# A change to a kernel

A Trainium2 kernel in raw Bass. Each change is traced through the code before it is run; then its result is given, and at the end why.

## The inputs

From the reference program:

~~~python
kernel_name = 'mk_hybrid_d1_jaxref_r8_a5a37f'
~~~

The reference program's inputs, by name, type and shape:

~~~text
L0_attn_a_x: float32 [4, 1024, 128]
L0_attn_a_cos: float32 [256, 128]
L0_attn_a_sin: float32 [256, 128]
L0_attn_a_Wq: float32 [128, 1024]
L0_attn_a_Wk: float32 [128, 3072]
L0_attn_a_Wv: float32 [128, 3072]
L0_attn_a_Wb: float32 [128, 24]
L0_attn_a_Wa: float32 [128, 8]
L0_attn_a_A_log: float32 [8]
L0_attn_a_dt_bias: float32 [8]
L0_attn_a_conv_q: float32 [1024, 4]
L0_attn_a_conv_k: float32 [3072, 4]
L0_attn_a_conv_v: float32 [3072, 4]
L0_attn_a_Wg: float32 [128, 1024]
L0_attn_a_rms_weight: float32 [128]
L0_attn_a_Wo: float32 [1024, 128]
L0_attn_b_ln_g: float32 [128]
L0_attn_b_ln_b: float32 [128]
L0_attn_b_Wx: float32 [128, 128]
L0_attn_b_Ww: float32 [128, 128]
L0_attn_b_bw: float32 [128]
L0_attn_b_Wk: float32 [128, 128]
L0_attn_b_Wv: float32 [128, 128]
L0_attn_b_Wr: float32 [128, 128]
L0_attn_b_Wo: float32 [128, 128]
L0_ffn_router_W: float32 [128, 15]
L0_ffn_router_b: float32 [15]
L0_ffn_sW1: float32 [128, 128]
L0_ffn_sb1: float32 [128]
L0_ffn_sW2: float32 [128, 128]
L0_ffn_sb2: float32 [128]
L0_ffn_eW1: float32 [15, 128, 128]
L0_ffn_eb1: float32 [15, 128]
L0_ffn_eW2: float32 [15, 128, 128]
L0_ffn_eb2: float32 [15, 128]
~~~

## The kernel

This version passes the check below. Parts that the changes do not touch are left out, as marked.

~~~python
import math
from contextlib import ExitStack
import numpy as np
import concourse.bass as bass
from concourse import mybir
F32 = mybir.dt.float32
BF16 = mybir.dt.bfloat16
ALU = mybir.AluOpType
ACT = mybir.ActivationFunctionType
AX = mybir.AxisListType
B, T, D = 4, 1024, 128
NTOK = B * T
NH, NHH, TAPS = 8, 3, 4
TC = 32
R = NHH * TC
NCC = 2
SPAN = NCC * TC
U = B * NCC
KSTEPS = T // SPAN
PAD = TAPS - 1
HU = U // 2
TILE = 512
NT = NTOK // TILE
E_N, TOPK = 15, 3
# ... lines 25 to 31 stand in the diff
    c = {
        "c_ident": np.eye(128, dtype=np.float32),
# ... lines 34 to 40 stand in the diff
    }
    a = np.arange(128)
    s, t = a[:, None] % 32, np.arange(32)[None, :]
    bm = [(s == t).astype(np.float32)]
    for l in range(5):
        h = 1 << l
        bm.append(((s // (2 * h) == t // (2 * h)) & (s // h < t // h)).astype(np.float32))
# ... lines 48 to 50 left out
def semaphores(nc, ctx):
    held = []
    def sem(name):
        held.append(nc.alloc_semaphore(name))
        return held[-1]
    def end():
        nc.clear_and_free_semaphores(held)
# ... lines 58 to 96 stand in the diff
        xo = ctx.enter_context(nc.sbuf_tensor("xout", [128, NTOK // 128, D], F32))
        ps = [ctx.enter_context(nc.psum_tensor(f"st{i}", [128, TILE], F32)) for i in range(4)]
        turned, kept, stored = (new_sem(n) for n in ("st_turned", "st_kept", "st_stored"))
        block = ctx.enter_context(nc.Block())
        dst = g.dram["out"].rearrange("b t d -> (b t) d").rearrange("(j p) d -> p j d", p=128)
        @block.tensor
        def _(pe):
            for i in range(NT):
                if i >= 4:
                    pe.wait_ge(kept, i - 3)
                for a in range(4):
                    o = TILE * (i % 2) + 128 * a
                    last = nc.tensor.transpose(ps[i % 4][:, 128 * a:128 * a + 128], g.xT[:, i // 2, o:o + 128], g.ident[:, :])
                last.then_inc(turned, 1)
        @block.scalar
        def _(act):
            for i in range(NT):
                act.wait_ge(turned, i + 1)
                nc.scalar.activation(xo[:, 4 * i:4 * i + 4, :], ps[i % 4][:, :].rearrange("p (a d) -> p a d", a=4), ACT.Copy).then_inc(kept, 1)
        @block.sync
        def _(sp):
            for q in range(4):
                sp.wait_ge(kept, 2 * q + 2)
                sp.dma_start(dst[:, 8 * q:8 * q + 8, :], xo[:, 8 * q:8 * q + 8, :]).then_inc(stored, 16)
            sp.wait_ge(stored, 64)
def layernorm(nc, g, tag, src, affine=None, fetch=None, fetched=None):
    QUARTER = TILE // 4
    EPS = 1e-5
    root_scale, root_bias = (1.0, EPS) if affine is None else (1.0 + EPS, EPS * EPS)
    with ExitStack() as ctx:
        new_sem = semaphores(nc, ctx)
        sb = lambda n, s: ctx.enter_context(nc.sbuf_tensor(tag + n, s, F32))
        pb = lambda n: [ctx.enter_context(nc.psum_tensor(f"{tag}{n}{i}", [128, TILE], F32)) for i in range(2)]
        cen, var, rep = pb("cen"), pb("var"), pb("rep")
        xc = sb("xc", [128, 4, TILE])
        sq = sb("sq", [128, 2, TILE])
        rs = sb("rs", [128, 4, QUARTER])
        eps = sb("eps", [128, 1])
        centred, squared, copied, varied, rooted, inverted, spread, scaled, normed, eps_ready = (
            new_sem(tag + n) for n in ("centred", "squared", "copied", "varied", "rooted", "inverted", "spread", "scaled", "normed", "eps_ready"))
        block = ctx.enter_context(nc.Block())
        if fetch is not None:
            @block.sync
            def _(sp):
                fetch(sp)
        @block.tensor
        def _(pe):
            def centre(i):
                if i >= 2:
                    pe.wait_ge(copied, i - 1)
                nc.tensor.matmul(cen[i % 2][:, :], g.centre[:, :], src(i), start=True, stop=True).then_inc(centred, 1)
# ... lines 148 to 171 left out
        def _(act):
            def take(i):
                act.wait_ge(centred, i + 1)
                if i >= 2:
                    act.wait_ge(varied, i - 1)
                nc.scalar.activation(sq[:, i % 2, :], cen[i % 2][:, :], ACT.Square).then_inc(squared, 1)
                if i >= 4:
                    act.wait_ge(scaled, i - 3)
                nc.scalar.activation(xc[:, i % 4, :], cen[i % 2][:, :], ACT.Copy).then_inc(copied, 1)
            def root(i):
                act.wait_ge(varied, i + 1)
                if i >= 4:
                    act.wait_ge(spread, i - 3)
                nc.scalar.activation(rs[:, i % 4, :], var[i % 2][:, 0:QUARTER], ACT.Sqrt, scale=root_scale, bias=eps[:, :]).then_inc(rooted, 1)
            act.wait_ge(eps_ready, 1)
            take(0)
            take(1)
            for i in range(NT):
                root(i)
                if i + 2 < NT:
                    take(i + 2)
        @block.vector
        def _(dve):
            def invert(i):
                dve.wait_ge(rooted, i + 1)
                nc.vector.reciprocal(rs[:, i % 4, :], rs[:, i % 4, :]).then_inc(inverted, 1)
            def norm(i):
                dve.wait_ge(spread, i + 1)
                dve.wait_ge(copied, i + 1)
                dst = g.xn[:, i // 2, PAD + TILE * (i % 2):PAD + TILE * (i % 2 + 1)]
                if affine is None:
                    nc.vector.tensor_tensor(dst, rep[i % 2][:, :], xc[:, i % 4, :], ALU.mult).then_inc(scaled, 1)
                else:
                    nc.vector.tensor_tensor(xc[:, i % 4, :], rep[i % 2][:, :], xc[:, i % 4, :], ALU.mult).then_inc(normed, 1)
                    dve.wait_ge(normed, i + 1)
                    nc.vector.tensor_scalar(dst, xc[:, i % 4, :], affine[0], affine[1], ALU.mult, ALU.add).then_inc(scaled, 1)
            nc.vector.memset(eps[:, :], root_bias).then_inc(eps_ready, 1)
            invert(0)
            if fetched is not None:
                dve.wait_ge(*fetched)
            for i in range(NT):
                if i + 1 < NT:
                    invert(i + 1)
                norm(i)
# ... lines 216 to 249 stand in the diff
                sp.dma_start(bd[:, :, NC * b:NC * (b + 1)], bsig[TC * b:TC * (b + 1), :, :]).then_inc(b_out, 16)
            sp.wait_ge(b_out, 16 * B)
# ... lines 252 to 347 stand in the diff
    NQ = NS // GROUP
    BACK = 2 * GROUP + 3
    RING = BACK + 5
    SETS = 4
    BLK = R // NHH
    with ExitStack() as ctx:
# ... lines 354 to 361 stand in the diff
        kq = two("kq", [128, U, 128])
        kqgA = two("kqgA", [128, U, 128])
        conv_k, conv_v = sb("conv_k", [128, 4, B, SPAN]), sb("conv_v", [128, NHH, B, SPAN])
# ... lines 365 to 367 left out
        recA = two("recA", [128, U * 128 + U * TC])
# ... lines 369 to 372 left out
        At, X = two("At", [R, BLK, BLK]), two("X", [R, BLK, BLK])
# ... lines 374 to 376 left out
        apkB, Dd = two("apkB", [64, U, 64]), two("Dd", [64, U, 64])
        Yf = two("Yf", [R, U, R])
        Zt = sb("Zt", [R, U, 64])
# ... lines 380 to 382 left out
        S, Sg = two("S", [128, B, 128]), sb("Sg", [128, B, 128])
# ... lines 384 to 388 left out
        pb = lambda n, s: ctx.enter_context(nc.psum_tensor(n, s, F32))
        PP, TG = [pb(f"PP{i}", [128, TILE]) for i in range(2)], pb("TG", [128, U, 128])
# ... lines 391 to 398 left out
        ev = new_sem
        per_c = lambda n: [ev(f"{n}{c}") for c in range(NCC)]
# ... lines 401 to 403 left out
        ktr_mm, ksum_ev, kr_ev, gram_mm, ap_ev, vtr_mm, vr_ev = (per_c(n) for n in ("ktr_mm", "ksum_ready", "kr_ready", "gram_mm", "ap_ready", "vtr_mm", "vr_ready"))
        ss_ev, rinv_ev, step_ev, es_ev, rk_ev = (ev(n) for n in ("ss_ready", "rinv_ready", "step_ready", "es_ready", "rk_ready"))
        zm_mm, zev_ev, wm_mm, w12_ev, m3_mm, yev_ev = (ev(n) for n in ("zm_mm", "z_ready", "wm_mm", "w12_ready", "m3_mm", "y_ready"))
        ks_mm, rhs_ev, w_mm, wev_ev, sr_mm, o_mm, sg_ev, sup_ev, mo_ev = (
            per_c(n) for n in ("ks_mm", "rhs_ready", "w_mm", "w_ready", "s_mm", "o_mm", "sg_ready", "state_ready", "osum_ready"))
        fs_ev, fo_ev, osb_ev, ot_mm, og_ev, out_mm, acc_ev = (ev(n) for n in ("osum_eps_ready", "oscale_ready", "o_ready", "ot_mm", "og_ready", "out_mm", "acc_ready"))
        tm_ev, sub_ev, xinit_ev, xt_ev = (ev(n) for n in ("tm_ready", "sub_ready", "x_zeroed", "xt_ready"))
# ... lines 411 to 417 stand in the diff
            return 0 <= n < NS
        def last_of(n):
            return min(n, NS - 1)
        def slot(n):
            return (n // KSTEPS) % SETS * KSTEPS + n % KSTEPS
# ... lines 423 to 429 left out
        def half(t, hf):
# ... lines 431 to 434 left out
        COST = [0.4 + 0.0041 * (BLK - 1 - j) * (j + 1) for j in range(BLK - 1)]
# ... lines 436 to 442 left out
        def sub_steps(k, spot):
            cells, at = GROUP * SPOTS, k * SPOTS + spot
            total, acc, found = sum(COST), 0.0, []
            for j, c in enumerate(COST):
                if min(cells - 1, int(acc / total * cells)) == at:
                    found.append(j)
                acc += c
            return found
# ... lines 451 to 467 stand in the diff
                need(sp, vsilu_ev, KSTEPS * (h - 1) - 1)
                need(sp, out_mm, KSTEPS * (h - 1) - 1)
                sp.dma_start(wv[h % 2][:, :, :], cols("Wv", 3, h)).then_inc(ld_wv[h % 2], 16)
                sp.dma_start(tv[h % 2][:, :, :], taps("conv_v", h)).then_inc(ld_wv[h % 2], 16)
                sp.dma_start(wg[h % 2][:, :], g.dram["Wg"][:, 128 * h:128 * (h + 1)]).then_inc(ld_wv[h % 2], 16)
                sp.dma_start(wo[h % 2][:, :], g.dram["Wo"][128 * h:128 * (h + 1), :]).then_inc(ld_wv[h % 2], 16)
            def dec_load(N):
                if not live(N):
                    return
# ... lines 477 to 483 stand in the diff
                    return
                need(sp, kqg_ev, N)
                sp.dma_start(kqg_d[slot(N)], kqgA[N % 2][:, :, :].rearrange("p u x -> p (u x)")).then_inc(st_kqg[N % 2], 16)
# ... lines 487 to 523 left out
            def y_load(N):
# ... lines 525 to 529 left out
                for b in range(NHH):
                    o = slice(BLK * b, BLK * (b + 1))
                    sp.dma_start(Yf[N % 2][o, :, o], y_d[q, lanes(N, b)].rearrange("u c r -> c u r")).then_inc(ld_y[N % 2], 16)
# ... lines 533 to 540 left out
            def x_store(q, k):
# ... lines 542 to 544 left out
                sp.dma_start(x_d[q], X[q % 2][:, :, :]).then_inc(st_x[q % 2], 16)
                need(sp, xt_ev, q)
                sp.dma_start(y_d[q], At[q % 2][:, :, :]).then_inc(st_y[q % 2], 16)
            def weights(n, k):
                if k == 8:
# ... lines 550 to 556 stand in the diff
                x_store(*group_at(f, 2 * GROUP + 1))
                rec_load(c)
                da_load(c + 1)
                weights(*divmod(f, KSTEPS))
# ... lines 561 to 566 left out
        def _(pool):
            def x_zero(q, k):
# ... lines 569 to 573 left out
                nc.gpsimd.memset(X[q % 2][:, :, :], 0.0).then_inc(xinit_ev, 1)
# ... lines 575 to 612 left out
            def rk_(N):
# ... lines 614 to 617 left out
                nc.gpsimd.tensor_tensor(rk[:, N % RING, :], ss[0:R, :], g.half[0:R, :], ALU.pow).then_inc(rk_ev, 1)
            def subst(q, k, spots):
                if q is None:
                    return
                for j in (j for spot in spots for j in sub_steps(k, spot)):
# ... lines 623 to 627 left out
                    rows, cols = BLK - 1 - j, j + 1
                    sh = [R, rows, cols]
                    t = tmp[:, 0:rows * cols].rearrange("p (r c) -> p r c", r=rows)
                    nc.gpsimd.tensor_tensor(t, At[q % 2][:, j, j + 1:].unsqueeze(2).broadcast_to(sh), X[q % 2][:, j, 0:cols].unsqueeze(1).broadcast_to(sh), ALU.mult).then_inc(tm_ev, 1)
# ... lines 632 to 637 stand in the diff
                fo_(r - 1)
                kqg(f - 1)
# ... lines 640 to 645 left out
        def _(act):
# ... lines 647 to 678 left out
            def tap0(N, name):
# ... lines 680 to 682 left out
                src = PP[i % 2][:, 0:B * (PAD + SPAN)].rearrange("p (b t) -> p b t", b=B)
# ... lines 684 to 778 left out
        def _(dve):
# ... lines 780 to 828 left out
            def tap_of(N, name, j):
                i, x = TILES[name], N // KSTEPS % 2
                src = PP[i % 2][:, 0:B * (PAD + SPAN)].rearrange("p (b t) -> p b t", b=B)
# ... lines 832 to 851 left out
            def ap(N, hf):
                if not live(N):
                    return
                need(dve, gram_mm[hf], N)
                if N >= 2:
                    dve.wait_ge(st_ap[N % 2], 4 * uses(N - 2))
                nc.vector.tensor_tensor(half(apkA[N % 2][:, :, :], hf).rearrange("p u (t i) -> p u t i", i=NHH),
                                        gram_bank(N, hf)[0:R, :, 0:R].rearrange("p u (t i) -> p u t i", i=NHH),
                                        half(es[:, :, :], hf).unsqueeze(3).broadcast_to([R, HU, TC, NHH]), ALU.mult)
                dst = half(recA[N % 2][0:R, U * 128:].rearrange("p (u n) -> p u n", n=TC), hf)
                nc.vector.tensor_tensor(dst, gram_bank(N, hf)[0:R, :, R:128], half(es[:, :, :], hf), ALU.mult).then_inc(ap_ev[hf], 1)
            def vr(N, hf):
# ... lines 864 to 867 left out
                nc.vector.tensor_tensor(half(vrow[N % 2][:, :, :], hf), half(TG[0:R, :, :], hf), half(rk[:, N % RING, :], hf).unsqueeze(2).broadcast_to([R, HU, 128]), ALU.mult).then_inc(vr_ev[hf], 1)
            def osb_(N):
# ... lines 870 to 873 left out
                nc.vector.tensor_tensor(osb[:, :, :], o_ps, fo[:, :].unsqueeze(2).broadcast_to([128, NCC, 128]), ALU.mult).then_inc(osb_ev, 1)
            def og_(N):
# ... lines 876 to 880 left out
                nc.vector.scalar_tensor_tensor(og[:, :], ot_ps, rmsw[:, :], gate[N % 2][:, :, :, :].rearrange("p c b t -> p (c b t)"), ALU.mult, ALU.mult).then_inc(og_ev, 1)
            def acc_(N):
                if not live(N):
                    return
                need(dve, out_mm, N)
# ... lines 886 to 896 stand in the diff
                tap1(c, "v0")
                osb_(r - 1)
# ... lines 899 to 933 left out
        def _(pe):
            mm = nc.tensor.matmul
# ... lines 936 to 1123 left out
def normed_mixture(nc, g, tag):
    NE = E_N + 1
    QUARTER = TILE // 4
    DEEP = 4
    GROUPS = [(0, 4), (4, 8), (8, 12), (12, E_N)]
    with ExitStack() as ctx:
        new_sem = semaphores(nc, ctx)
        sb = lambda n, s: ctx.enter_context(nc.sbuf_tensor(tag + n, s, F32))
        pb = lambda n: ctx.enter_context(nc.psum_tensor(tag + n, [128, TILE], F32))
        sem = lambda n: new_sem(tag + n)
# ... lines 1134 to 1138 left out
        sq = sb("sq", [128, 2, TILE])
        rs = sb("rs", [128, 4, QUARTER])
# ... lines 1141 to 1149 left out
        gates = [sb(f"gates{i}", [128, E_N, TILE]) for i in range(2)]
# ... lines 1151 to 1153 left out
        py = [pb(f"py{i}") for i in range(2)]
        pl, pt = pb("pl"), pb("pt")
        cen, var, rep = ph[0:2], ph[2:4], py
        centred, squared, copied, varied, rooted, inverted, spread, scaled, eps_ready = (
            sem(n) for n in ("centred", "squared", "copied", "varied", "rooted", "inverted", "spread", "scaled", "eps_ready"))
        h_mm, relu, hs_ev, y_mm = (per_e(n) for n in ("h_mm", "relu", "scaled_h", "y_mm"))
        lt_mm, lt_ev, tr_mm, mx_ev, sub_ev, exp_ev, den_ev, rden_ev, p_ev, top_ev, topf_ev, m_ev, cw_ev, ct_mm, ct_ev, acc_ev = (
            sem(n) for n in ("lt_mm", "lt_ready", "tr_mm", "max_ready", "sub_ready", "exp_ready", "den_ready", "rden_ready", "p_ready",
                             "top_ready", "top3_ready", "match_ready", "cw_ready", "ct_mm", "cwt_ready", "acc_ready"))
        zeroed, router_in, w1_in, w2_in, gates_out = (sem(n) for n in ("zeroed", "router_in", "w1_in", "w2_in", "gates_out"))
        gates_in = [[sem(f"gates_in{p}_{k}") for k in range(len(GROUPS))] for p in range(2)]
        block = ctx.enter_context(nc.Block())
# ... lines 1166 to 1169 left out
        def _(sp):
            sp.wait_ge(zeroed, 1)
            sp.dma_start(rw[:, 0:E_N], d["router_W"], allow_slow_non_contiguous=True).then_inc(router_in, 16)
            sp.dma_start(rb[0:E_N, :], d["router_b"].unsqueeze(1), allow_slow_non_contiguous=True).then_inc(router_in, 16)
            sp.dma_start(w1[:, 0:E_N, :], d["eW1"].rearrange("e d h -> d e h")).then_inc(w1_in, 16)
            sp.dma_start(w1[:, E_N, :], d["sW1"]).then_inc(w1_in, 16)
            sp.dma_start(b1[:, 0:E_N], d["eb1"].rearrange("e h -> h e"), allow_slow_non_contiguous=True).then_inc(w1_in, 16)
            sp.dma_start(b1[:, E_N:NE], d["sb1"].unsqueeze(1), allow_slow_non_contiguous=True).then_inc(w1_in, 16)
            sp.dma_start(w2[:, 0:E_N, :], d["eW2"].rearrange("e d h -> d e h")).then_inc(w2_in, 16)
            sp.dma_start(w2[:, E_N, :], d["sW2"]).then_inc(w2_in, 16)
            sp.dma_start(b2[0:E_N, :], d["eb2"]).then_inc(w2_in, 16)
            sp.dma_start(b2[E_N:NE, :], d["sb2"].unsqueeze(0)).then_inc(w2_in, 16)
            for n in range(NT):
                sp.wait_ge(ct_ev, n + 1)
                sp.dma_start(gates_d[n % 2], cwt[n % 2][0:E_N, :]).then_inc(gates_out, 16)
                sp.wait_ge(gates_out, 16 * (n + 1))
                need(sp, hs_ev[E_N - 1], n - 2)
                for k, (a, b) in enumerate(GROUPS):
                    sp.dma_start(gates[n % 2][:, a:b, :], gates_d[n % 2, a:b].partition_broadcast(128)).then_inc(gates_in[n % 2][k], 16)
# ... lines 1189 to 1191 left out
            def centre(i):
                need(pe, copied, i - 2)
                mm(cen[i % 2][:, :], g.centre[:, :], x_of(i), start=True, stop=True).then_inc(centred, 1)
# ... lines 1195 to 1319 left out
            def norm(i):
                dve.wait_ge(spread, i + 1)
                dve.wait_ge(copied, i + 1)
                nc.vector.tensor_tensor(xn_of(i), rep[i % 2][:, :], xc[:, i % 4, :], ALU.mult).then_inc(scaled, 1)
# ... lines 1324 to 1399 left out
def decay_attention(nc, g):
    NG = NTOK // 128
    NGB = NG // B
    LV = 7
    MASKED = 6
    with ExitStack() as ctx:
        new_sem = semaphores(nc, ctx)
        sb = lambda n, s: ctx.enter_context(nc.sbuf_tensor("b_" + n, s, F32))
        sem = lambda n: new_sem("b_" + n)
# ... lines 1409 to 1416 left out
        loaded, gain_in = sem("loaded"), sem("gain_in")
# ... lines 1418 to 1420 left out
        def fetch(sp):
            sp.dma_start(gain[:, 0:1], d["b_ln_g"].unsqueeze(1)).then_inc(gain_in, 16)
            sp.dma_start(gain[:, 1:2], d["b_ln_b"].unsqueeze(1)).then_inc(gain_in, 16)
            for dst, src in loads:
                sp.dma_start(dst, src).then_inc(loaded, 16)
        layernorm(nc, g, "ln2", lambda i: g.xT[:, i // 2, TILE * (i % 2):TILE * (i % 2 + 1)],
                  affine=(gain[:, 0:1], gain[:, 1:2]), fetch=fetch, fetched=(gain_in, 32))
        P = sb("P", [128, NG, 2, 128])
        kBr = sb("kBr", [128, NG, 128])
        z1 = sb("z1", [128, 2, TILE])
        S = sb("S", [128, 2, B, 128])
        uS = sb("uS", [128, 2, B, 128])
        oT = sb("oT", [128, 2, B, 128])
        pair = [ctx.enter_context(nc.psum_tensor(f"b_pair{i}", [128, 2, TILE], F32)) for i in range(4)]
        bank = [pair[i // 2][:, i % 2, :] for i in range(8)]
        mm = nc.tensor.matmul
        zx, zx_ev, z_mm, f_ev, k_mm, k_ev, r_mm, r_ev, v_mm, v_ev, nb_ev = (
            sem(n) for n in ("zx", "zx_ready", "z_mm", "f_ready", "k_mm", "k_ready", "r_mm", "r_ready", "v_mm", "v_ready", "neg_bias"))
        p_mm, p_ev, far_ev, up_ev, t_ev, cleared, spread_ev = (
            sem(n) for n in ("p_mm", "p_ready", "far_ready", "up_ready", "rk_updated", "p_cleared", "p_spread"))
        kt_mm, kt_ev, u_mm, u_ev, s_ev, a_mm, o_ev, y_mm, y_ev, z_ev = (
            sem(n) for n in ("kt_mm", "kt_ready", "u_mm", "u_ready", "s_ready", "a_mm", "o_ready", "y_mm", "y_ready", "s_zero"))
# ... lines 1443 to 1446 left out
        before = {n: max((m for m in range(n) if pair_of(m) == pair_of(n)), default=None) for n in range(NP)}
        far_no = {key: NEAR + i for i, key in enumerate(FAR)}
        block = ctx.enter_context(nc.Block())
# ... lines 1450 to 1464 left out
        for kind, x in steps():
# ... lines 1466 to 1468 left out
        def _(pe):
# ... lines 1470 to 1510 left out
            def far(l, b):
# ... lines 1512 to 1514 left out
                H = 1 << (l - 1)
# ... lines 1516 to 1570 left out
        def _(act):
# ... lines 1572 to 1579 left out
            def far(l, b):
                n = far_no[l, b]
                H = 1 << (l - 1)
                act.wait_ge(p_mm, n + 1)
                for c in range(0, 128, 2 * H):
                    src = pair[pair_of(n)][c:c + H, :, 0:H * NGB].rearrange("p h (q t) -> p h q t", t=H)
                    dst = P[c:c + H, b * NGB:(b + 1) * NGB, :, c + H:c + 2 * H].rearrange("p q h t -> p h q t")
# ... lines 1587 to 1612 left out
        def _(pool):
            nc.gpsimd.memset(P[:, :, :, :], 0.0).then_inc(cleared, 1)
        @block.vector
        def _(dve):
# ... lines 1617 to 1621 left out
            def near(l, b):
                n = near_no[l, b]
                dve.wait_ge(p_mm, n + 1)
                dst = Pc[:, b * NGB:(b + 1) * NGB, :, :].rearrange("p q h t -> p h q t")
                src = pair[pair_of(n)][:, :, 0:32 * NGB].rearrange("p h (q t) -> p h q t", t=32)
# ... lines 1627 to 1663 left out
            def add(n):
# ... lines 1665 to 1667 left out
            for n in range(NGB):
                if n + 1 < NGB:
# ... lines 1670 to 1678 left out
                    last.then_inc(s_ev, 1)
# ... lines 1680 to 1685 left out
def build(nc, dram, phases="abcd"):
    with ExitStack() as ctx:
        sb = lambda n, s, dt=F32: ctx.enter_context(nc.sbuf_tensor(n, s, dt))
        g = Shared()
        g.dram = dram
        g.xT = sb("xT", [128, B, T])
        g.xn = sb("xn", [128, B, PAD + T])
        g.ident = sb("ident", [128, 128])
# ... lines 1694 to 1728 stand in the diff
        normed_mixture(nc, g, "f2")
        store_rows(nc, g)
def kernel(**inputs):
# ... lines 1732 to 1734 left out
    arrays, dram = {}, {}
    named = [(s, np.ascontiguousarray(inputs[n])) for s, n in INS] + list(constants().items())
    for name, a in named:
        arrays[f"in_{name}_dram"] = a
        dram[name] = nc.dram_tensor(f"in_{name}_dram", a.shape, mybir.dt.from_np(a.dtype), kind="ExternalInput").ap()
    dram["out"] = nc.dram_tensor("out_0_dram", (B, T, D), F32, kind="ExternalOutput").ap()
# ... lines 1741 to 1743 left out
~~~

## The check

Each version is built for the chip and then run in the instruction-level simulator with its race detector on. The run must end, and the outputs must be finite and agree with the reference within bounds. A version can fail by a data race, a semaphore race, a deadlock, NaN or inf, wrong values, a read of memory that it has not written, or a refusal by the build. The simulator fills memory that was never written with NaN and refuses most reads of bytes that still belong to an earlier tile.

## Change 1, to the kernel above

~~~diff
--- before.py
+++ after.py
@@ -25,7 +25,6 @@
 class Shared:
     dram = head = next = None
 def constants():
-    t = np.arange(R) // NHH
     j = np.arange(TC)
     blocks = np.kron(np.eye(B), np.ones((TC, TC)))
     upto = (j[:, None] <= j[None, :]).astype(np.float32)
@@ -34,7 +33,6 @@
         "c_mean": np.full((128, 128), 1.0 / D, np.float32),
         "c_centre": (np.eye(128) - 1.0 / D).astype(np.float32),
         "c_pick": (np.arange(128)[:, None, None] == 32 * np.arange(4)[None, :, None]).repeat(128, 2).astype(np.float32),
-        "c_tri": (j[None, :] >= t[:, None]).astype(np.float32),
         "c_upto4": np.tile(upto, (B, 1)),
         "c_upto_bd": (blocks * np.tile(upto, (B, B))).astype(np.float32),
         "c_after_bd": (blocks * np.tile(1 - upto, (B, B))).astype(np.float32),
@@ -58,39 +56,6 @@
         nc.all_engine_barrier()
     ctx.callback(end)
     return sem
-def load_rows(nc, g):
-    with ExitStack() as ctx:
-        new_sem = semaphores(nc, ctx)
-        xin = ctx.enter_context(nc.sbuf_tensor("xin", [128, NTOK // 128, D], F32))
-        ps = [ctx.enter_context(nc.psum_tensor(f"ld{i}", [128, TILE], F32)) for i in range(4)]
-        loaded, cst, turned, kept = (new_sem(n) for n in ("ld_x", "ld_cst", "ld_turned", "ld_kept"))
-        block = ctx.enter_context(nc.Block())
-        src = g.dram["x"].rearrange("b t d -> (b t) d").rearrange("(j p) d -> p j d", p=128)
-        @block.sync
-        def _(sp):
-            n = 0
-            for name, dst in g.const_loads:
-                sp.dma_start(dst, g.dram[name]).then_inc(cst, 16)
-                n += 16
-            sp.wait_ge(cst, n)
-            for q in range(4):
-                sp.dma_start(xin[:, 8 * q:8 * q + 8, :], src[:, 8 * q:8 * q + 8, :]).then_inc(loaded, 16)
-                sp.wait_ge(loaded, 16 * (q + 1))
-        @block.tensor
-        def _(pe):
-            pe.wait_ge(cst, 16 * len(g.const_loads))
-            for i in range(NT):
-                pe.wait_ge(loaded, 16 * (i // 2 + 1))
-                if i >= 4:
-                    pe.wait_ge(kept, i - 3)
-                for a in range(4):
-                    last = nc.tensor.transpose(ps[i % 4][:, 128 * a:128 * a + 128], xin[:, 4 * i + a, :], g.ident[:, :])
-                last.then_inc(turned, 1)
-        @block.scalar
-        def _(act):
-            for i in range(NT):
-                act.wait_ge(turned, i + 1)
-                nc.scalar.activation(g.xT[:, i // 2, TILE * (i % 2):TILE * (i % 2 + 1)], ps[i % 4][:, :], ACT.Copy).then_inc(kept, 1)
 def store_rows(nc, g):
     with ExitStack() as ctx:
         new_sem = semaphores(nc, ctx)
@@ -216,34 +181,59 @@
 def need(eng, sem, n):
     if n >= 0:
         eng.wait_ge(sem, n + 1)
-def decay_tables(nc, g):
+def prologue(nc, g, fetch):
+    NC = T // TC
+    QB = NTOK // 128 // B
     with ExitStack() as ctx:
         new_sem = semaphores(nc, ctx)
-        sb = lambda n, s: ctx.enter_context(nc.sbuf_tensor(n, s, F32))
-        NC = T // TC
+        sb = lambda n, s: ctx.enter_context(nc.sbuf_tensor("p_" + n, s, F32))
+        sem = lambda n: new_sem("p_" + n)
+        xin, xh, sq = (sb(n, [128, NTOK // 128, D]) for n in ("xin", "xh", "sq"))
+        nm, var, rs = (sb(n, [128, NTOK // 128]) for n in ("nm", "var", "rs"))
+        mhalf = sb("mhalf", [128, QB])
         wba = sb("wba", [128, 32])
         small = sb("small", [128, 3, NH])
         bsig = sb("bsig", [128, NHH * NH, NC])
-        z, m, e, s, s2, p, gt = (sb("sp_" + n, [128, NH, NC]) for n in ("z", "m", "e", "s", "s2", "p", "gt"))
+        z, e, s, s2, p, gt = (sb(n, [128, NH, NC]) for n in ("z", "e", "s", "s2", "p", "gt"))
         upto4, upto_bd, after_bd = sb("upto4", [128, TC]), sb("upto_bd", [128, 128]), sb("after_bd", [128, 128])
         gx = sb("gx", [128, 2, 128])
         gm = sb("gm", [128, 2, NC, TC])
-        ex = sb("ex", [128, NH, NC * TC])
-        GA = ctx.enter_context(nc.psum_tensor("ga", [128, NC, 32], F32))
-        GE = [ctx.enter_context(nc.psum_tensor(f"ge{i}", [128, 2, TILE], F32)) for i in range(2)]
-        GD = ctx.enter_context(nc.psum_tensor("gd", [128, 2, 128], F32))
-        w_in, mm, sig_ev, b2_ev, b_out, b_in, al_ev, chain, ex_sp, gt_ev, gd_mm, gx_ev, gm_ev, e_mm, e_ev, mask_ev, t_out, a_out = (
-            new_sem("dt_" + n) for n in ("w", "mm", "sig", "beta", "beta_out", "beta_in", "alog", "chain", "exp", "gt", "gd_mm", "gx", "gm", "e_mm", "e_exp", "masked", "out", "act_out"))
+        ex = g.ex
+        pair = [ctx.enter_context(nc.psum_tensor(f"p_pair{i}", [128, 2, TILE], F32)) for i in range(2)]
+        GA = ctx.enter_context(nc.psum_tensor("p_ga", [128, NC, 32], F32))
+        GD = ctx.enter_context(nc.psum_tensor("p_gd", [128, 2, 128], F32))
+        RAW, HAT = pair
+        GE = pair
+        ld_id, cst, w_in = sem("ld_ident"), sem("ld_const"), sem("ld_weights")
+        ld_x = [sem(f"ld_x{q}") for q in range(B)]
+        preset, sum_ev, nm_ev, cent_ev, sq_ev, ve_ev, rs_ev, hat_ev = (
+            sem(n) for n in ("preset", "sum", "mean", "centred", "squared", "var_eps", "root", "normed"))
+        raw_mm, x_ev, hat_mm, xn_ev, ga_mm = (sem(n) for n in ("raw_mm", "x_ready", "hat_mm", "xn_ready", "ga_mm"))
+        z_ev, min_ev, e_ev, al_ev, nal_ev, sig_ev, b2_ev, b_out, b_in = (
+            sem(n) for n in ("z", "min", "exp", "alog", "neg_alog", "sig", "beta", "beta_out", "beta_in"))
+        se_ev, inv_ev, s_ev, s2_ev, p_ev, t_ev, gt_ev = (sem(n) for n in ("s_plus", "s_inv", "s", "s2", "p", "sp", "gt"))
+        gd_mm, gx_ev, gm_ev, ge_mm, ex_ev, mask_ev = (sem(n) for n in ("gd_mm", "gx", "gm", "ge_mm", "ex", "masked"))
         block = ctx.enter_context(nc.Block())
+        d = g.dram
+        blocks = lambda t, q: t[:, QB * q:QB * (q + 1), :]
         @block.sync
         def _(sp):
-            sp.dma_start(wba[:, 0:NHH * NH], g.dram["Wb"]).then_inc(w_in, 16)
-            sp.dma_start(wba[:, NHH * NH:32], g.dram["Wa"]).then_inc(w_in, 16)
-            sp.dma_start(small[:, 0, :], g.dram["dt_bias"].partition_broadcast(128)).then_inc(w_in, 16)
-            sp.dma_start(small[:, 1, :], g.dram["A_log"].partition_broadcast(128)).then_inc(w_in, 16)
-            sp.dma_start(upto4[:, :], g.dram["c_upto4"]).then_inc(w_in, 16)
-            sp.dma_start(upto_bd[:, :], g.dram["c_upto_bd"]).then_inc(w_in, 16)
-            sp.dma_start(after_bd[:, :], g.dram["c_after_bd"]).then_inc(w_in, 16)
+            src = d["x"].rearrange("b t d -> (b t) d").rearrange("(j p) d -> p j d", p=128)
+            sp.dma_start(g.ident[:, :], d["c_ident"]).then_inc(ld_id, 16)
+            for q in range(B):
+                sp.dma_start(blocks(xin, q), blocks(src, q)).then_inc(ld_x[q], 16)
+            sp.dma_start(wba[:, 0:NHH * NH], d["Wb"]).then_inc(w_in, 16)
+            sp.dma_start(wba[:, NHH * NH:32], d["Wa"]).then_inc(w_in, 16)
+            sp.dma_start(small[:, 0, :], d["dt_bias"].partition_broadcast(128)).then_inc(w_in, 16)
+            sp.dma_start(small[:, 1, :], d["A_log"].partition_broadcast(128)).then_inc(w_in, 16)
+            sp.dma_start(upto4[:, :], d["c_upto4"]).then_inc(w_in, 16)
+            sp.dma_start(upto_bd[:, :], d["c_upto_bd"]).then_inc(w_in, 16)
+            sp.dma_start(after_bd[:, :], d["c_after_bd"]).then_inc(w_in, 16)
+            fetch(sp)
+            sp.dma_start(g.mean[:, :], d["c_mean"]).then_inc(cst, 16)
+            sp.dma_start(g.centre[:, :], d["c_centre"]).then_inc(cst, 16)
+            sp.dma_start(g.pick[:, :, :], d["c_pick"]).then_inc(cst, 16)
+            sp.dma_start(g.rms_in[:, :], d["rms_weight"].unsqueeze(1)).then_inc(cst, 16)
             sp.wait_ge(b2_ev, 1)
             bd = g.beta_d.rearrange("(t i) h x -> t (i h) x", i=NHH)
             for b in range(B):
@@ -252,96 +242,178 @@
             sp.dma_start(g.beta[:, :, :], g.beta_d).then_inc(b_in, 16)
             sp.wait_ge(gx_ev, 1)
             for h in range(NH):
-                sp.dma_start(g.gdec_d[h].rearrange("b (c t) -> c b t", t=TC), gx[32 * (h % 4):32 * (h % 4) + 32, h // 4, :].rearrange("c (b t) -> c b t", b=B)).then_inc(t_out, 16)
+                sp.dma_start(g.gdec_d[h].rearrange("b (c t) -> c b t", t=TC), gx[32 * (h % 4):32 * (h % 4) + 32, h // 4, :].rearrange("c (b t) -> c b t", b=B)).then_inc(g.gdec_out, 16)
             for h in range(NH):
                 sp.wait_ge(mask_ev, h + 1)
-                for b in range(0, B, 2):
-                    for i in range(NHH):
-                        sp.dma_start(g.edec_d[h].rearrange("(t i) b x -> i b t x", i=NHH)[i, b], ex[TC * b:TC * (b + 1), h, :]).then_inc(t_out, 16)
-            sp.wait_ge(t_out, 16 * (NH + NH * 2 * NHH))
+                for b in range(B):
+                    sp.dma_start(g.edec_d[h, :, :, b, :], ex[TC * b:TC * (b + 1), h, :].rearrange("t (s x) -> t s x", x=SPAN)).then_inc(g.edec_out[h], 16)
+            sp.wait_ge(g.gdec_out, 16 * NH)
+            sp.wait_ge(cst, 16 * 4)
             sp.wait_ge(b_in, 16)
         @block.tensor
         def _(pe):
+            def turn(dst, src, q, sem):
+                for a in range(2):
+                    for k in range(4):
+                        last = nc.tensor.transpose(dst[:, a, 128 * k:128 * k + 128], src[:, QB * q + 4 * a + k, :], g.ident[:, :])
+                    last.then_inc(sem, 1)
+            def raw(q):
+                pe.wait_ge(ld_x[q], 16)
+                need(pe, x_ev, 2 * q - 1)
+                turn(RAW, xin, q, raw_mm)
+            def hat(q):
+                pe.wait_ge(hat_ev, q + 1)
+                need(pe, xn_ev, 2 * q - 1)
+                turn(HAT, xh, q, hat_mm)
+            def gates(q):
+                pe.wait_ge(xn_ev, 2 * q + 2)
+                for c in range(NC):
+                    last = nc.tensor.matmul(GA[TC * q:TC * (q + 1), c, :], g.xn[:, q, PAD + TC * c:PAD + TC * (c + 1)], wba[:, :], start=True, stop=True)
+                last.then_inc(ga_mm, 1)
+            pe.wait_ge(ld_id, 16)
+            raw(0)
+            raw(1)
+            hat(0)
+            raw(2)
             pe.wait_ge(w_in, 16 * 7)
-            for c in range(NC):
-                for b in range(B):
-                    last = nc.tensor.matmul(GA[TC * b:TC * (b + 1), c, :], g.xn[:, b, PAD + TC * c:PAD + TC * (c + 1)], wba[:, :], start=True, stop=True)
-            last.then_inc(mm, 1)
+            hat(1)
+            gates(0)
+            raw(3)
+            hat(2)
+            gates(1)
+            hat(3)
+            gates(2)
+            gates(3)
             pe.wait_ge(gt_ev, 1)
             for a in range(2):
                 last = nc.tensor.matmul(GD[:, a, :], gt[:, 4 * a:4 * a + 4, :].rearrange("p h c -> p (h c)"), upto_bd[:, :], start=True, stop=True)
             last.then_inc(gd_mm, 1)
+            pe.wait_ge(x_ev, 2 * B)
             for h in range(NH):
                 pe.wait_ge(gm_ev, h + 1)
-                if h >= 2:
-                    pe.wait_ge(e_ev, h - 1)
+                need(pe, ex_ev, h - 2)
                 for a in range(2):
                     last = nc.tensor.matmul(GE[h % 2][:, a, :], after_bd[:, :], gm[:, h % 2, 16 * a:16 * (a + 1), :], start=True, stop=True)
-                last.then_inc(e_mm, 1)
+                last.then_inc(ge_mm, 1)
         @block.scalar
         def _(act):
-            act.wait_ge(chain, 1)
-            nc.scalar.activation(bsig[:, :, :].rearrange("p e c -> p c e"), GA[:, :, 0:NHH * NH], ACT.Sigmoid).then_inc(sig_ev, 1)
+            def keep_x(q):
+                for a in range(2):
+                    act.wait_ge(raw_mm, 2 * q + a + 1)
+                    nc.scalar.activation(g.xT[:, q, TILE * a:TILE * (a + 1)], RAW[:, a, :], ACT.Copy).then_inc(x_ev, 1)
+            def square(q):
+                act.wait_ge(cent_ev, q + 1)
+                for j in range(QB * q, QB * (q + 1)):
+                    last = nc.scalar.activation(sq[:, j, :], xh[:, j, :], ACT.Square, accum_out=var[:, j:j + 1])
+                last.then_inc(sq_ev, 1)
+            def keep_xn(q):
+                for a in range(2):
+                    act.wait_ge(hat_mm, 2 * q + a + 1)
+                    nc.scalar.activation(g.xn[:, q, PAD + TILE * a:PAD + TILE * (a + 1)], HAT[:, a, :], ACT.Copy).then_inc(xn_ev, 1)
+            for q in range(B):
+                keep_x(q)
+                square(q)
+                if q:
+                    keep_xn(q - 1)
+            keep_xn(B - 1)
+            act.wait_ge(min_ev, 1)
+            nc.scalar.activation(e[:, :, :], e[:, :, :], ACT.Exp).then_inc(e_ev, 1)
             act.wait_ge(w_in, 16 * 7)
             nc.scalar.activation(small[:, 2, :], small[:, 1, :], ACT.Exp).then_inc(al_ev, 1)
-            act.wait_ge(chain, 2)
-            nc.scalar.activation(e[:, :, :], e[:, :, :], ACT.Exp).then_inc(ex_sp, 1)
+            act.wait_ge(al_ev, 1)
+            nc.scalar.activation(small[:, 2, :], small[:, 2, :], ACT.Copy, scale=-1.0).then_inc(nal_ev, 1)
+            act.wait_ge(z_ev, 1)
+            nc.scalar.activation(bsig[:, :, :].rearrange("p e c -> p c e"), GA[:, :, 0:NHH * NH], ACT.Sigmoid).then_inc(sig_ev, 1)
+            act.wait_ge(sig_ev, 1)
+            nc.scalar.activation(bsig[:, :, :], bsig[:, :, :], ACT.Copy, scale=2.0).then_inc(b2_ev, 1)
             act.wait_ge(gd_mm, 1)
             nc.scalar.activation(gx[:, :, :], GD[:, :, :], ACT.Exp).then_inc(gx_ev, 1)
             for h in range(NH):
-                act.wait_ge(e_mm, h + 1)
-                for a in range(2):
-                    last = nc.scalar.activation(ex[:, h, TILE * a:TILE * (a + 1)], GE[h % 2][:, a, :], ACT.Exp)
-                last.then_inc(e_ev, 1)
-            for h in range(NH):
-                act.wait_ge(mask_ev, h + 1)
-                for b in range(1, B, 2):
-                    for i in range(NHH):
-                        nc.scalar.dma_start(g.edec_d[h].rearrange("(t i) b x -> i b t x", i=NHH)[i, b], ex[TC * b:TC * (b + 1), h, :]).then_inc(a_out, 16)
-            act.wait_ge(a_out, 16 * NH * 2 * NHH)
+                act.wait_ge(ge_mm, h + 1)
+                nc.scalar.activation(ex[:, h, :], GE[h % 2][:, :, :].rearrange("p a x -> p (a x)"), ACT.Exp).then_inc(ex_ev, 1)
         @block.gpsimd
         def _(pool):
-            def gm_of(h):
-                if h >= 2:
-                    pool.wait_ge(e_mm, h - 1)
-                nc.gpsimd.tensor_tensor(gm[:, h % 2, :, :], gt[:, h, :].unsqueeze(2).broadcast_to([128, NC, TC]),
-                                        upto4[:, :].unsqueeze(1).broadcast_to([128, NC, TC]), ALU.mult).then_inc(gm_ev, 1)
-            pool.wait_ge(gt_ev, 1)
-            for h in range(NH):
-                gm_of(h)
+            nc.gpsimd.memset(mhalf[:, :], -0.5)
+            nc.gpsimd.memset(g.xn[:, :, 0:PAD], 0.0)
+            nc.gpsimd.memset(g.half[:, :], 0.5)
+            nc.gpsimd.memset(g.minus_half[:, :], -0.5).then_inc(preset, 1)
+            pool.wait_ge(preset, 1)
+            for q in range(B):
+                pool.wait_ge(ve_ev, q + 1)
+                c = slice(QB * q, QB * (q + 1))
+                nc.gpsimd.tensor_tensor(rs[:, c], var[:, c], mhalf[:, :], ALU.pow).then_inc(rs_ev, 1)
         @block.vector
         def _(dve):
-            n = [0]
-            def link(ins):
-                n[0] += 1
-                ins.then_inc(chain, 1)
-                dve.wait_ge(chain, n[0])
+            c = lambda q: slice(QB * q, QB * (q + 1))
+            wide = lambda t, q: t[:, c(q)].unsqueeze(2).broadcast_to([128, QB, D])
+            def total(q):
+                dve.wait_ge(ld_x[q], 16)
+                nc.vector.tensor_reduce(nm[:, c(q)], blocks(xin, q), AX.X, ALU.add).then_inc(sum_ev, 1)
+            def mean(q):
+                dve.wait_ge(sum_ev, q + 1)
+                nc.vector.tensor_scalar(nm[:, c(q)], nm[:, c(q)], -1.0 / D, None, ALU.mult).then_inc(nm_ev, 1)
+            def centre(q):
+                dve.wait_ge(nm_ev, q + 1)
+                nc.vector.tensor_tensor(blocks(xh, q), blocks(xin, q), wide(nm, q), ALU.add).then_inc(cent_ev, 1)
+            def var_eps(q):
+                dve.wait_ge(sq_ev, q + 1)
+                nc.vector.tensor_scalar(var[:, c(q)], var[:, c(q)], 1.0 / D, 1e-5, ALU.mult, ALU.add).then_inc(ve_ev, 1)
+            def norm(q):
+                dve.wait_ge(rs_ev, q + 1)
+                nc.vector.tensor_tensor(blocks(xh, q), blocks(xh, q), wide(rs, q), ALU.mult).then_inc(hat_ev, 1)
+            total(0)
+            mean(0)
+            centre(0)
+            for q in range(1, B):
+                total(q)
+                mean(q)
+                var_eps(q - 1)
+                centre(q)
+                norm(q - 1)
+            var_eps(B - 1)
+            norm(B - 1)
             dve.wait_ge(w_in, 16 * 7)
-            dve.wait_ge(mm, 1)
+            dve.wait_ge(ga_mm, B)
             bias = small[:, 0, :].unsqueeze(2).broadcast_to([128, NH, NC])
-            link(nc.vector.tensor_tensor(z[:, :, :], GA[:, :, NHH * NH:32].rearrange("p c h -> p h c"), bias, ALU.add))
-            link(nc.vector.scalar_tensor_tensor(e[:, :, :], z[:, :, :], -1.0, z[:, :, :], ALU.mult, ALU.min))
-            dve.wait_ge(sig_ev, 1)
-            nc.vector.tensor_scalar(bsig[:, :, :], bsig[:, :, :], 2.0, None, ALU.mult).then_inc(b2_ev, 1)
-            link(nc.vector.tensor_scalar(m[:, :, :], z[:, :, :], 0.0, None, ALU.max))
-            dve.wait_ge(ex_sp, 1)
-            link(nc.vector.tensor_scalar(s[:, :, :], e[:, :, :], 2.0, None, ALU.add))
-            link(nc.vector.reciprocal(s[:, :, :], s[:, :, :]))
-            link(nc.vector.tensor_tensor(s[:, :, :], s[:, :, :], e[:, :, :], ALU.mult))
-            link(nc.vector.tensor_tensor(s2[:, :, :], s[:, :, :], s[:, :, :], ALU.mult))
-            link(nc.vector.tensor_scalar(p[:, :, :], s2[:, :, :], 2.0 / 17, 2.0 / 15, ALU.mult, ALU.add))
-            for c in (13, 11, 9, 7, 5, 3, 1):
-                link(nc.vector.tensor_tensor(p[:, :, :], p[:, :, :], s2[:, :, :], ALU.mult))
-                link(nc.vector.tensor_scalar(p[:, :, :], p[:, :, :], 2.0 / c, None, ALU.add))
-            link(nc.vector.tensor_tensor(p[:, :, :], p[:, :, :], s[:, :, :], ALU.mult))
-            link(nc.vector.tensor_tensor(p[:, :, :], p[:, :, :], m[:, :, :], ALU.add))
-            dve.wait_ge(al_ev, 1)
-            ea = small[:, 2, :].unsqueeze(2).broadcast_to([128, NH, NC])
-            nc.vector.scalar_tensor_tensor(gt[:, :, :], p[:, :, :], -1.0, ea, ALU.mult, ALU.mult).then_inc(gt_ev, 1)
+            nc.vector.tensor_tensor(z[:, :, :], GA[:, :, NHH * NH:32].rearrange("p c h -> p h c"), bias, ALU.add).then_inc(z_ev, 1)
+            dve.wait_ge(z_ev, 1)
+            nc.vector.scalar_tensor_tensor(e[:, :, :], z[:, :, :], -1.0, z[:, :, :], ALU.mult, ALU.min).then_inc(min_ev, 1)
+            dve.wait_ge(e_ev, 1)
+            nc.vector.tensor_scalar(s[:, :, :], e[:, :, :], 2.0, None, ALU.add).then_inc(se_ev, 1)
+            dve.wait_ge(se_ev, 1)
+            nc.vector.reciprocal(s[:, :, :], s[:, :, :]).then_inc(inv_ev, 1)
+            dve.wait_ge(inv_ev, 1)
+            nc.vector.tensor_tensor(s[:, :, :], s[:, :, :], e[:, :, :], ALU.mult).then_inc(s_ev, 1)
+            dve.wait_ge(s_ev, 1)
+            nc.vector.tensor_tensor(s2[:, :, :], s[:, :, :], s[:, :, :], ALU.mult).then_inc(s2_ev, 1)
+            dve.wait_ge(s2_ev, 1)
+            nc.vector.tensor_scalar(p[:, :, :], s2[:, :, :], 2.0 / 17, None, ALU.mult).then_inc(p_ev, 1)
+            terms = (15, 13, 11, 9, 7, 5, 3)
+            for k, n in enumerate(terms):
+                dve.wait_ge(p_ev, k + 1)
+                nc.vector.scalar_tensor_tensor(p[:, :, :], p[:, :, :], 2.0 / n, s2[:, :, :], ALU.add, ALU.mult).then_inc(p_ev, 1)
+            dve.wait_ge(p_ev, len(terms) + 1)
+            nc.vector.scalar_tensor_tensor(p[:, :, :], p[:, :, :], 2.0, s[:, :, :], ALU.add, ALU.mult).then_inc(p_ev, 1)
+            dve.wait_ge(p_ev, len(terms) + 2)
+            nc.vector.scalar_tensor_tensor(p[:, :, :], z[:, :, :], 0.0, p[:, :, :], ALU.max, ALU.add).then_inc(t_ev, 1)
+            dve.wait_ge(t_ev, 1)
+            dve.wait_ge(nal_ev, 1)
+            nc.vector.tensor_tensor(gt[:, :, :], p[:, :, :], small[:, 2, :].unsqueeze(2).broadcast_to([128, NH, NC]), ALU.mult).then_inc(gt_ev, 1)
+            upto = upto4[:, :].unsqueeze(1).broadcast_to([128, NC, TC])
+            def sums(h):
+                if h == NH:
+                    return
+                need(dve, ge_mm, h - 2)
+                nc.vector.tensor_tensor(gm[:, h % 2, :, :], gt[:, h, :].unsqueeze(2).broadcast_to([128, NC, TC]), upto, ALU.mult).then_inc(gm_ev, 1)
+            dve.wait_ge(gt_ev, 1)
+            sums(0)
+            sums(1)
             for h in range(NH):
-                dve.wait_ge(e_ev, h + 1)
+                dve.wait_ge(ex_ev, h + 1)
                 x = ex[:, h, :].rearrange("p (c t) -> p c t", t=TC)
-                nc.vector.tensor_tensor(x, x, upto4[:, :].unsqueeze(1).broadcast_to([128, NC, TC]), ALU.mult).then_inc(mask_ev, 1)
+                nc.vector.tensor_tensor(x, x, upto, ALU.mult).then_inc(mask_ev, 1)
+                if h + 2 < NH:
+                    sums(h + 2)
 def delta_attention(nc, g):
     NS = NH * KSTEPS
     GROUP = 4
@@ -354,8 +426,19 @@
         new_sem = semaphores(nc, ctx)
         sb = lambda n, s, dt=F32: ctx.enter_context(nc.sbuf_tensor(n, s, dt))
         two = lambda n, s: [sb(f"{n}{i}", s) for i in range(2)]
-        wk, wv = two("wk", [128, 4, 128]), two("wv", [128, NHH, 128])
-        tk, tv = two("tk", [128, 4, TAPS]), two("tv", [128, NHH, TAPS])
+        wk, tk = two("wk", [128, 4, 128]), two("tk", [128, 4, TAPS])
+        ld_wk = [new_sem(f"ld_wk{i}") for i in range(2)]
+        g.gdec_out, g.edec_out = new_sem("gdec_out"), [new_sem(f"edec_out{h}") for h in range(NH)]
+        cols = lambda w, n, h: g.dram[w].rearrange("d (i x c) -> x d i c", x=NH, c=128)[h]
+        taps = lambda w, h: g.dram[w].rearrange("(i x c) k -> x c i k", x=NH, c=128)[h]
+        def wk_fetch(sp, h):
+            sp.dma_start(wk[h % 2][:, 0:3, :], cols("Wk", 3, h)).then_inc(ld_wk[h % 2], 16)
+            sp.dma_start(wk[h % 2][:, 3:4, :], cols("Wq", 1, h)).then_inc(ld_wk[h % 2], 16)
+            sp.dma_start(tk[h % 2][:, 0:3, :], taps("conv_k", h)).then_inc(ld_wk[h % 2], 16)
+            sp.dma_start(tk[h % 2][:, 3:4, :], taps("conv_q", h)).then_inc(ld_wk[h % 2], 16)
+        g.ex = sb("ex", [128, NH, T])
+        prologue(nc, g, lambda sp: wk_fetch(sp, 0))
+        wv, tv = two("wv", [128, NHH, 128]), two("tv", [128, NHH, TAPS])
         wg, wo = two("wg", [128, 128]), two("wo", [128, 128])
         rmsw = sb("rmsw", [128, 1])
         edec, gdec = two("edec", [R, B, SPAN]), two("gdec", [128, B, SPAN])
@@ -411,7 +494,7 @@
         ld_dec, ld_kqg, ld_rec, ld_da, ld_y = (per_c(n) for n in ("ld_dec", "ld_kqg", "ld_rec", "ld_da", "ld_y"))
         st_kqg, st_rec, st_ap = (per_c(n) for n in ("st_kqg", "st_rec", "st_ap"))
         ld_at, st_x, st_y = per_c("ld_at"), per_c("st_x"), per_c("st_y")
-        ld_wk, ld_wv = per_c("ld_wk"), per_c("ld_wv")
+        ld_wv = per_c("ld_wv")
         preset_ev, rms_ev = ev("preset"), ev("rms_ready")
         block = ctx.enter_context(nc.Block())
         def live(n):
@@ -451,17 +534,12 @@
         NF = NS + BACK + 3
         @block.sync
         def _(sp):
-            cols = lambda w, n, h: g.dram[w].rearrange("d (i x c) -> x d i c", x=NH, c=128)[h]
-            taps = lambda w, h: g.dram[w].rearrange("(i x c) k -> x c i k", x=NH, c=128)[h]
             def wk_load(h):
                 if not 0 <= h < NH:
                     return
                 need(sp, ksilu_ev, KSTEPS * (h - 1) - 1)
                 need(sp, qsilu_ev, KSTEPS * (h - 1) - 1)
-                sp.dma_start(wk[h % 2][:, 0:3, :], cols("Wk", 3, h)).then_inc(ld_wk[h % 2], 16)
-                sp.dma_start(wk[h % 2][:, 3:4, :], cols("Wq", 1, h)).then_inc(ld_wk[h % 2], 16)
-                sp.dma_start(tk[h % 2][:, 0:3, :], taps("conv_k", h)).then_inc(ld_wk[h % 2], 16)
-                sp.dma_start(tk[h % 2][:, 3:4, :], taps("conv_q", h)).then_inc(ld_wk[h % 2], 16)
+                wk_fetch(sp, h)
             def wv_load(h):
                 if not 0 <= h < NH:
                     return
@@ -477,7 +555,10 @@
                 h, s = divmod(N, KSTEPS)
                 need(sp, es_ev, N - 2)
                 need(sp, gend_ev, N - 2)
-                sp.dma_start(edec[N % 2][:, :, :], g.edec_d[h, :, :, SPAN * s:SPAN * (s + 1)]).then_inc(ld_dec[N % 2], 16)
+                if s == 0:
+                    sp.wait_ge(g.edec_out[h], 16 * B)
+                src = g.edec_d[h, :, s, :, :].rearrange("t b x -> t (b x)").unsqueeze(1).broadcast_to([TC, NHH, B * SPAN])
+                sp.dma_start(edec[N % 2][:, :, :].rearrange("p b x -> p (b x)"), src).then_inc(ld_dec[N % 2], 16)
                 sp.dma_start(gdec[N % 2][:, :, :], g.gdec_d[h, :, SPAN * s:SPAN * (s + 1)].partition_broadcast(128)).then_inc(ld_dec[N % 2], 16)
             def kqg_store(N):
                 if not live(N):
@@ -550,7 +631,6 @@
                     wk_load(n + 1)
                 if k == 2:
                     wv_load(n)
-            wk_load(0)
             for f in range(NF):
                 r, c = f - BACK - 1, f - BACK
                 at_load(*group_at(f, GROUP + 1))
@@ -632,6 +712,9 @@
                     need(pool, tm_ev, n)
                     x = X[q % 2][:, j + 1:, 0:cols]
                     nc.gpsimd.tensor_tensor(x, x, t, ALU.subtract).then_inc(sub_ev, 1)
+            for t in (Zt, Yf[0], Yf[1], Dd[0], Dd[1]):
+                nc.gpsimd.memset(t[:, :, :], 0.0)
+            nc.gpsimd.memset(S[0][:, :, :], 0.0).then_inc(preset_ev, 1)
             for f in range(NF):
                 r, c = f - BACK - 1, f - BACK
                 x_zero(*group_at(f, 3))
@@ -886,11 +969,7 @@
                 o = N % KSTEPS * SPAN
                 x = g.xT[:, :, o:o + SPAN].rearrange("p b (c t) -> p c b t", t=TC)
                 nc.vector.tensor_tensor(x, SD[:, 0:256].rearrange("p (c b t) -> p c b t", c=NCC, b=B), x, ALU.add).then_inc(acc_ev, 1)
-            dve.wait_ge(g.rms_sem, 16)
             nc.vector.tensor_scalar(rmsw[:, :], g.rms_in[:, :], math.sqrt(128.0), None, ALU.mult).then_inc(rms_ev, 1)
-            for t in (Zt, Yf[0], Yf[1], Dd[0], Dd[1]):
-                nc.vector.memset(t[:, :, :], 0.0)
-            nc.vector.memset(S[0][:, :, :], 0.0).then_inc(preset_ev, 1)
             dve.wait_ge(rms_ev, 1)
             for f in range(NF):
                 r, c = f - BACK - 1, f - BACK
@@ -1694,35 +1773,15 @@
         g.mean = sb("mean", [128, 128])
         g.centre = sb("centre", [128, 128])
         g.pick = sb("pick", [128, 4, 128])
-        g.ones = sb("ones", [128, 1])
         g.half = sb("half", [128, U])
         g.minus_half = sb("minus_half", [128, NCC])
-        zeroed = ctx.enter_context(nc.semaphore("zeroed"))
-        g.rms_sem = ctx.enter_context(nc.semaphore("rms_in"))
         with ExitStack() as a:
             sa = lambda n, s: a.enter_context(nc.sbuf_tensor(n, s, F32))
-            g.tri = sa("tri", [R, TC])
             g.beta = sa("beta", [R, NH, NTOK // TC])
             g.rms_in = sa("rms_w", [128, 1])
             g.beta_d = nc.dram_tensor("beta_d", (R, NH, NTOK // TC), F32, kind="Internal").ap()
             g.gdec_d = nc.dram_tensor("gdec_d", (NH, B, T), F32, kind="Internal").ap()
-            g.edec_d = nc.dram_tensor("edec_d", (NH, R, B, T), F32, kind="Internal").ap()
-            g.const_loads = [("c_ident", g.ident[:, :]), ("c_mean", g.mean[:, :]), ("c_centre", g.centre[:, :]), ("c_pick", g.pick[:, :, :]), ("c_tri", g.tri[:, :])]
-            load_rows(nc, g)
-            with nc.Block() as b:
-                @b.vector
-                def _(dve):
-                    nc.vector.memset(g.xn[:, :, 0:PAD], 0.0)
-                    nc.vector.memset(g.half[:, :], 0.5)
-                    nc.vector.memset(g.minus_half[:, :], -0.5)
-                    nc.vector.memset(g.ones[:, :], 1.0).then_inc(zeroed, 1)
-                    dve.wait_ge(zeroed, 1)
-                @b.sync
-                def _(sp):
-                    sp.dma_start(g.rms_in[:, :], dram["rms_weight"].unsqueeze(1)).then_inc(g.rms_sem, 16)
-                    sp.wait_ge(g.rms_sem, 16)
-            layernorm(nc, g, "ln0", lambda i: g.xT[:, i // 2, TILE * (i % 2):TILE * (i % 2 + 1)])
-            decay_tables(nc, g)
+            g.edec_d = nc.dram_tensor("edec_d", (NH, TC, KSTEPS, B, SPAN), F32, kind="Internal").ap()
             delta_attention(nc, g)
         normed_mixture(nc, g, "f1")
         decay_attention(nc, g)
~~~

### Trace

1. The hunks in order.
- `constants` drops `t` and `c_tri`.
- `load_rows` goes.
- `decay_tables` becomes `prologue`, which holds input load, row-wise layernorm, transposes, gates, softplus and decay tables. It uses `p_` buffers, `pair` (4 banks), `GA` (2), `GD` (1) and about 45 semaphores.
- `delta_attention` allocates `wk`, `tk`, `ld_wk`, `gdec_out`, `edec_out[8]` and `g.ex`, then calls `prologue`.
- `dec_load` reads a new `edec_d` layout after an `edec_out` wait.
- `wk_load(0)` moves into the prologue.
- The presets of `Zt`, `Yf`, `Dd`, `S[0]` move from Vector to Pool.
- The `rms_sem` wait goes.
- `build` drops `ones`, `tri`, `zeroed`, `rms_sem`, `load_rows`, `ln0` and `decay_tables`.

2. Constants. Does a printed line still use the removed `t` or `tri`? The remaining dictionary entries use `j`, `blocks` and `upto`, and the later `s, t = ...` defines its own `t`. Uses of `g.tri` or `g.ones` in omitted lines cannot be seen. `g.ident` is loaded under `ld_id`; mean, centre, pick and rms_in go under `cst`, waited at `16 * 4` for four DMAs.

3. PE against ACT in the first half: can it deadlock?
- PE order is raw0, raw1, hat0, raw2, hat1, gates0, raw3, hat2, gates1, hat3, gates2, gates3.
- ACT order is x0, sq0, x1, sq1, xn0, x2, sq2, xn1, x3, sq3, xn2, xn3.
- raw1 needs `x_ev` 2, given by x0. hat0 needs `hat_ev` 1; Vector reaches norm0 after total1, mean1, var_eps0 (needs sq0) and centre1.
- xn0 sits behind sq1, which needs `cent_ev` 2, and centre1 comes before norm0.
- Middle trip: raw2 needs `x_ev` 4 (x1). hat1 needs `xn_ev` 2 (xn0) and norm1, which needs sq1.
- raw3 needs `x_ev` 6 (x2, after xn0, fed by hat0).
- Last trip: hat3 needs `xn_ev` 6. xn2 follows sq3, which needs centre3, issued before norm2; hat2 needs only norm2. `keep_xn(3)` takes `hat_mm` 8. Nothing closes a cycle.

4. PSUM banks in that half. `raw(q)` waits for `x_ev >= 2q`, so both halves of RAW are copied before either is rewritten; HAT is the same through `xn_ev`. While ACT reads half 0, PE writes half 1, which is another bank. `GA` takes writes from PE only until `ga_mm` 4. Vector reads it for `z`, and ACT reads it only after `z_ev`, so the two readers never meet in a bank. The sum is 4 + 2 + 1 = 7 banks of 8.

5. Layernorm hazards. `mean` waits `sum_ev`, `centre` waits `nm_ev`, `var_eps` waits `sq_ev`. Does `norm(q)` overwrite `xh` while `square(q)` reads it? It waits `rs_ev`, whose Pool op waits `ve_ev`, issued after `sq_ev`, so no. Only the last of eight squares increments `sq_ev`; the Trainium skill's PSUM page calls ScalarE's queue strict FIFO, and all eight are on that queue. Pool's `mhalf` memset comes before the memset that increments `preset`. The GPSIMD page has each core take its instructions in turn and completion need all eight, so `preset` covers it. The arithmetic is xin − sum/128, then (sumsq/128 + 1e-5)^−0.5, as a layernorm wants. `accum_out` is one column per block, giving 32 columns for 32 blocks.

6. Gates. `gates(q)` reads `xn[:, q, PAD + ...]` after `xn_ev >= 2q+2`, and `wba` after `w_in` 112 (seven DMAs). Output is `GA[32q:32q+32, c, :]`, M = 32, N = 32, each group a single start matmul, so cleared bits lose no partial sum. The Pool memset of columns 0..2 of `xn` touches no column that is read or written there.

7. Softplus. s = e/(2+e); p starts at 2/17·s², seven terms 15..3 each do (p + 2/n)·s², then (p+2)·s, which is 2·atanh(s) = log(1+e). Then max(z,0)+p. Counts: `p_ev` is 1 after the start; trip k=0 waits 1, k=3 waits 4, k=6 waits 7 and leaves 8. `len(terms)+1` = 8, then 9 is waited. `gt` multiplies by `small[:, 2, :]`, already negated under `al_ev` then `nal_ev`. The sign agrees with the old −p·exp(A). ACT waits `min_ev` before `z_ev`, and both come from earlier Vector instructions, so no cycle.

8. The head loop. `GE = pair` reuses RAW and HAT: PE waits `x_ev` 8, and gates3 already waited `xn_ev` 8. h=0,1 run freely; h=2 needs `ex_ev` 1; h=7 needs `ex_ev` 6. `sums(2)` needs `ge_mm` 1, before which `gm[0]` was read. `sums(7)` is issued at h=5. Vector at h waits `ex_ev` h+1, whose `gm` was issued two trips before. ACT reads two banks at once; the advanced page says trn2 allows several PSUM banks in one instruction. The mask follows `ex_ev`, the store follows `mask_ev`.

9. `edec_d` layout. Store: `edec_d[h, :, :, b, :]` is [32,16,64], source `ex[32b.., h, :]` as [32,16,64]. Load: `[h, :, s]` gives [32,256], repeated over 3 to [32,3,256], into [96,256]. Row order is t·3+i, the same as `"(t i)"` in the old store and in `ap`. Element counts agree, 24576 each. Would unequal dimension lists be refused? The destination keeps partitions in dim 0 alone, which the SBUF page demands; the skill states no shape-equality rule for a DMA. This stays a small open risk.

10. Stores crossing the block end. `prologue` waits `gdec_out` 128 but not `edec_out`. Is `ex` freed or its semaphore cleared in flight? `g.ex` and `edec_out` belong to the outer stack. For each h, `dec_load` at `s == 0` waits `16 * B` = 64 for exactly four DMAs, and the s>0 loads follow on the same queue. All eight are waited before the end. `ld_wk[0]` gets its 64 from `wk_fetch(sp, 0)` as before, now earlier, into buffers owned outside. `bsig` and `gx` stores are covered by `b_out` and `gdec_out` before release.

11. Moved presets. Pool writes `Zt`, `Yf`, `Dd`, `S[0]` and gives `preset_ev` 1. Did Vector lean on its own order? The printed Vector lines ahead of its loop wait only `rms_ev`; its uses of these buffers are in omitted lines. `x_zero` and `subst` follow the memsets on Pool, so anything fed by Y comes after them. `S[0]` and `Dd` cannot be settled from print. `rms_in` was awaited by SP before the prologue ended, so its Vector read is covered by the block end.

12. Space. `g.ex` adds 8·1024·4 = 32 KiB through the whole delta phase. In the prologue: globals about 36 KiB, beta 4, ex 32, wk 4, three 16 KiB row buffers 48, and about 27 for the rest, near 151 KiB of about 208. The delta total cannot be formed because many allocations are left out; the printed ones leave room.

13. Weighing. No printed line gives a fault. The riskiest new access is the `edec` load of DMA stores still in flight past the prologue, closed by `sp.wait_ge(g.edec_out[h], 16 * B)`. Remaining doubts are the delta space, the unequal DMA shapes and Vector's unseen use of the Pool presets. The forecast is a pass.

Verdict before the run: it passes the check (chance of passing: 77 in 100).

### Result

The version passed the check. It also gave the right result on a Trainium2 chip.

## Why change 1 passed

A near version read memory that it had not written, or went out of bounds:

~~~text
RuntimeError: Attempt to read data for sbuf tensor p_ex (id: 41) accessed memory that's potentially conflicting with
  - Zt (line 427, 
~~~

From that version to this one:

~~~diff
--- before.py
+++ after.py
@@ -199,5 +199,5 @@
         gx = sb("gx", [128, 2, 128])
         gm = sb("gm", [128, 2, NC, TC])
-        ex = sb("ex", [128, NH, NC * TC])
+        ex = g.ex
         pair = [ctx.enter_context(nc.psum_tensor(f"p_pair{i}", [128, 2, TILE], F32)) for i in range(2)]
         GA = ctx.enter_context(nc.psum_tensor("p_ga", [128, NC, 32], F32))
@@ -437,4 +437,5 @@
             sp.dma_start(tk[h % 2][:, 0:3, :], taps("conv_k", h)).then_inc(ld_wk[h % 2], 16)
             sp.dma_start(tk[h % 2][:, 3:4, :], taps("conv_q", h)).then_inc(ld_wk[h % 2], 16)
+        g.ex = sb("ex", [128, NH, T])
         prologue(nc, g, lambda sp: wk_fetch(sp, 0))
         wv, tv = two("wv", [128, NHH, 128]), two("tv", [128, NHH, TAPS])
~~~

The easiest place to break is the store of the decay tables. `prologue` issues `sp.dma_start(g.edec_d[h, :, :, b, :], ex[TC * b:TC * (b + 1), h, :]...)`, 4 for each of 8 heads, and its sync block then waits for `g.gdec_out`, `cst` and `b_in`, never for `g.edec_out`. Those 32 stores may still read `ex` when the stack of `prologue` closes.

`g.ex = sb("ex", [128, NH, T])`, entered on the outer stack, keeps these bytes out of reuse. The DRAM side is held by `sp.wait_ge(g.edec_out[h], 16 * B)`, 64 for exactly four stores, ahead of each head's first `edec` load.

The near version had `ex = sb("ex", [128, NH, NC * TC])` inside `prologue`. The space was released at its end and given to later tensors. The message names a read of `p_ex` that conflicts with `Zt`, which the moved Pool memsets fill first. The reader is likely an `edec_d` store, since no other DMA source in `ex` exists and the compute readers end with the block.

The rule comes from the code and the message: a buffer must outlive each DMA that is not awaited before a later tensor given its space is written. The Trainium skill's DMA page adds that data is known to have moved only at the full semaphore count.

The trace in hindsight. The forecast was right. Step 10 decided it: it asked whether `ex` is freed in flight and closed that on the outer stack.
Step 3 is false in "hat2 needs only norm2": `need(pe, xn_ev, 2 * q - 1)` makes `hat(2)` wait for `xn_ev` 4 as well. `keep_xn(1)` gives that, and it comes before `keep_x(3)` in ACT's order, so there is still no cycle.
Step 12 is false in "about 27 for the rest, near 151 KiB": the remaining prologue buffers total 20224 bytes, about 20 KiB, so the sum is near 144 KiB.
Step 13 names as riskiest the `edec` load and closes it with the `edec_out` wait; the near version kept that wait and still failed, so the lifetime of `ex` was the sharper risk.
Steps 11 and 12 rested on left-out lines. The pass settles the unequal DMA shapes of step 9, the delta space and the Pool presets for this kernel in the checker.

To carry over. When a block's closing wait for a store is moved to a later consumer, check that the SBUF source is allocated on a stack that outlives that consumer's wait, besides checking that the consumer waits for the full count.
